# A change to a kernel

A Trainium2 kernel in raw Bass. Each change is traced through the code before it is run; then its result is given, and at the end why.

## The inputs

From the reference program:

~~~python
kernel_name = 'mk_gnn_resnorm_d2_gnn_r8_f70c3b'
~~~

The reference program's inputs, by name, type and shape:

~~~text
x: float32 [1250, 512]
src: int32 [21250]
dst: int32 [21250]
node_vec1: float32 [1250, 1]
L0_gnn_W1: float32 [512, 1024]
L0_gnn_b1: float32 [1024]
L0_gnn_W2: float32 [1024, 512]
L0_gnn_b2: float32 [512]
L0_gnn_eps: float32 [1]
L1_gnn_f_w1: float32 [64, 16]
L1_gnn_f_b1: float32 [16]
L1_gnn_f_w2: float32 [16, 16]
L1_gnn_f_b2: float32 [16]
L1_gnn_s1_w: float32 [4, 16, 512]
L1_gnn_s1_b: float32 [4, 512]
L1_gnn_b1_w: float32 [4, 16, 512]
L1_gnn_b1_b: float32 [4, 512]
L1_gnn_wq: float32 [4, 512, 512]
L1_gnn_bq: float32 [4, 512]
L1_gnn_wk: float32 [4, 512, 512]
L1_gnn_bk: float32 [4, 512]
L1_gnn_wv: float32 [4, 512, 512]
L1_gnn_bv: float32 [4, 512]
L1_gnn_wo: float32 [4, 512, 512]
L1_gnn_bo: float32 [4, 512]
L1_gnn_s2_w: float32 [4, 16, 512]
L1_gnn_s2_b: float32 [4, 512]
L1_gnn_b2_w: float32 [4, 16, 512]
L1_gnn_b2_b: float32 [4, 512]
L1_gnn_m_w1: float32 [4, 512, 512]
L1_gnn_m_b1: float32 [4, 512]
L1_gnn_m_w2: float32 [4, 512, 512]
L1_gnn_m_b2: float32 [4, 512]
~~~

## The kernel

This version passes the check below. Parts that the changes do not touch are left out, as marked.

~~~python
from contextlib import ExitStack
import numpy as np
import concourse.bass as bass
from concourse import mybir
ALU = mybir.AluOpType
ACT = mybir.ActivationFunctionType
AX = mybir.AxisListType
F32 = mybir.dt.float32
F32R = mybir.dt.float32r
BF16 = mybir.dt.bfloat16
F16 = mybir.dt.float16
I32 = mybir.dt.int32
P = 128
N = 1250
D = 512
# ... lines 16 to 18 left out
H = 4
KD = D // P
NT = -(-N // P)
NP = NT * P
ET = 125
NE = E // ET
# ... lines 25 to 29 left out
BANK = 512
# ... lines 31 to 34 left out
NG = NT // 2
UNITS = [(g, h, s) for g in range(NG) for h in range(H) for s in range(2)]
def rows(t):
    return min(P, N - t * P)
# ... lines 39 to 45 stand in the diff
def l0_jobs():
    jobs = [("XT", t, 0) for t in range(NT)]
    jobs += [("NB", m, g) for g in range(3) for m in range(KD)]
    jobs += [("H", m, g) for g in range(3) for m in range(H1 // P)]
    for job, step in ((("H", 0, 2), "C2"), (("H", 1, 1), "C1")):
# ... lines 51 to 55 left out
def turned_and_dense(product, dense, weights):
    jobs = []
    for i in range(NT + 1):
        mine = [(product, i, 0)] if i < NT else []
# ... lines 60 to 88 left out
    for gh in range(2):
# ... lines 90 to 94 left out
    def __init__(self, jobs, before=None):
        self.jobs, self.products, self.before = jobs, [], before
        first = before.next_bank if before else 0
        self.made, self.act_out, self.dve_out, self.bank = {}, {}, {}, {}
        made, act, dve = before.end if before else (0, 0, 0)
        for kind, a, b in jobs:
# ... lines 101 to 121 left out
        self.made, self.act, self.dve, self.block = made, act, dve, block
def gnn_kernel(nc, x_in, src, dst, noise, W1, b1, W2, b2, eps0, f_w1, f_b1, f_w2, f_b2, s1_w, s1_b,
# ... lines 124 to 133 left out
    U = len(UNITS)
    GH = NG * H
# ... lines 136 to 146 left out
    W_IN_BLOCK = {"WO": 3, "M1": 4, "M2": 5, "Q": 6, "K": 7, "V": 8}
# ... lines 148 to 151 left out
    def w_place(kind):
        return (W_IN_BLOCK[kind] + 1) % 2
# ... lines 154 to 159 stand in the diff
        def sb(name, shape, dt=F32):
            return ctx.enter_context(nc.sbuf_tensor(name, shape, dt))
        def sem(name):
# ... lines 163 to 181 stand in the diff
        offset = {}
        for name, size in SLAB:
            offset[name] = base
            base += size
        def at(part, plus, name, shape, dt=F32):
            return nc.alloc_sbuf_tensor_at(name, shape, dt, offset=offset[part] + plus)
        x = at("x", 0, "x", [P, NT, D])
# ... lines 189 to 215 stand in the diff
        x_high = at("w", 0, "x_high", [P, NT, D], F32R)
        x_low = at("x", 0, "x_low", [P, NT, D], F32R)
        mask_out = at("yp", 20480, "mask_out", [P, 2, NP])
        mask_log = at("yp", 30720, "mask_log", [P, 2, NP])
        hidden = at("kh", 0, "hidden", [P, H1 // P, N])
        w1_l0 = at("w", 20480, "w1_l0", [P, KD, H1])
        w2_l0 = at("w", 0, "w2_l0", [P, H1 // P, D])
# ... lines 223 to 237 left out
        earlier = at("yp", 24704, "earlier", [NT, NT])
# ... lines 239 to 244 left out
        ps = ctx.enter_context(nc.psum_tensor("ps", [P, 8, BANK], F32))
        ps_flat = ps[:].rearrange("p b c -> p (b c)")
        idx_in, x_in_s, small_in, noise_in = sem("idx_in"), sem("x_loaded"), sem("small_in"), sem("noise_in")
        w1_in, w2_in, b2_in = sem("w1_in"), sem("w2_in"), sem("b2_in")
        consts = sem("consts")
# ... lines 250 to 253 left out
        gap_ready, dst_hot_ready, minus_dst_ready = sem("dst_gap_ready"), sem("dst_hot_ready"), sem("minus_dst_ready")
        counts_out = sem("counts_out")
        cond_dve, cond_act = sem("cond_dve"), sem("cond_act")
        made = sem("product_made")
        act_out, dve_out = sem("copied_by_scalar"), sem("copied_by_vector")
        stat_s, mv_ready, rstd_ready, ve_s, biased = (
            sem("stats_made"), sem("mean_var_ready"), sem("rstd_ready"), sem("ve"), sem("bias_added"))
# ... lines 261 to 267 stand in the diff
        bqk_in, mb1_in, film_in = sem("bq_bk_in"), sem("m_b1_in"), sem("film_in")
        bv_in, bo_in, mb2_in = sem("bv_in"), sem("bo_in"), sem("m_b2_in")
        film_hi, film_ready = sem("film_high"), sem("film_ready")
        q_high, q_ready = sem("q_high"), sem("q_ready")
# ... lines 272 to 284 stand in the diff
            packed = eng.value_load(table[0:1, bass.ds(j, 1)], min_val=0, max_val=2 ** 24 - 1)
            first = eng.snap(packed & (QUADS_AT - 1)).with_bounds(min_val=0, max_val=NE - 1)
            quads = eng.snap((packed >> 8) & (BEFORE_AT // QUADS_AT - 1)).with_bounds(min_val=1, max_val=NE // HOT + 1)
            before = eng.snap(packed >> 14).with_bounds(min_val=0, max_val=NT * (NE // HOT + 1))
            return first, quads, before
        @block.sync
        def _(sp):
# ... lines 292 to 338 left out
                sp.wait_ge(l0_ready, t + 1)
                sp.dma_start(x_first[t * P:t * P + rows(t)], x[0:rows(t), t, :]).then_inc(x1_saved, 16)
# ... lines 341 to 346 stand in the diff
                load_mask(0)
# ... lines 348 to 353 stand in the diff
                sp.wait_ge(film_ready, 2 * i + 1)
# ... lines 355 to 366 stand in the diff
                    load_row(1, bo, i + 1, bo_in)
                    load_col(0, bq, i + 1, bqk_in)
# ... lines 369 to 373 left out
                if more:
                    sp.wait_ge(made, c.made + wo_m1.made["M1", KD - 1, 2])
                    load_w("Q", wq, i + 1)
                    sp.wait_ge(biased, i * 2 * NT + 2 * NT)
                    sp.wait_ge(h_ready, (i + 1) * 3 * KD)
                    load_row(2, m_b2, i + 1, mb2_in)
# ... lines 380 to 385 stand in the diff
            block_loads(last, False)
            sp.wait_ge(x1_saved, 16 * NT)
            for t in (*range(2, NT), 0, 1):
                if t == 2:
                    sp.wait_ge(summed, L * GH)
# ... lines 391 to 398 left out
        def _(pool):
            nc.gpsimd.memset(ident[:], 0.0).then_inc(consts, 1)
            nc.gpsimd.memset(half[:], -0.5).then_inc(consts, 1)
            nc.gpsimd.memset(edge[:, 0, :], -1.0).then_inc(consts, 1)
            nc.gpsimd.memset(edge[:, 1, :], -1.0).then_inc(consts, 1)
            pool.wait_ge(consts, 4)
            nc.gpsimd.affine_select(out=ident_r[:], in_=ident[:], compare_op=ALU.not_equal, fill=1.0, base=0,
                                    pattern=[[-1, P]], channel_multiplier=1).then_inc(consts, 1)
            nc.gpsimd.iota(iota_n[:], [[1, NP]], base=0, channel_multiplier=0,
                           allow_small_or_imprecise_dtypes=True).then_inc(consts, 1)
# ... lines 409 to 418 stand in the diff
                pool.sem_inc(passed)
                nc.gpsimd.tensor_scalar(ve[0:R, t:t + 1], mv[0:R, t, 1:2], EPS, None, ALU.add).then_inc(ve_s, 1)
                pool.wait_ge(ve_s, n + 1)
                nc.gpsimd.tensor_tensor(rstd[0:R, t:t + 1], ve[0:R, t:t + 1], half[0:R, :], ALU.pow).then_inc(rstd_ready, 1)
            def split_film(n):
                pool.wait_ge(film_in, (n + 1) * 12 * 16)
                pool.sem_inc(passed)
# ... lines 426 to 432 left out
            nc.gpsimd.affine_select(out=film_raw[0:32, 0:D], in_=film_raw[0:32, 0:D], compare_op=ALU.not_equal, fill=1.0,
                                    base=-17, pattern=[[0, D]], channel_multiplier=1).then_inc(padded, 1)
# ... lines 435 to 452 left out
            def add_bias(t, jl, c, row):
                R = rows(t)
                pool.wait_ge(dve_out, c.dve + jl.dve_out["FS", t, 0])
                nc.gpsimd.tensor_tensor(x[0:R, t, :], x[0:R, t, :], row_bias[0:R, row, :], ALU.add).then_inc(biased, 1)
            pool.wait_ge(x1_saved, 16 * NT)
# ... lines 458 to 463 stand in the diff
                nc.gpsimd.tensor_tensor(kh[:, 1, :, tile], q[:, :, tile], kh[:, 0, :, tile].bitcast(F32),
                                        ALU.subtract).then_inc(o_ready, 1)
            def pool_block(c, more):
# ... lines 467 to 472 stand in the diff
                for t in range(NT + 1):
                    if t + 2 < NT:
# ... lines 475 to 479 left out
                if more:
# ... lines 481 to 483 left out
                    for t in range(NT + 1):
                        if t < NT:
# ... lines 486 to 491 stand in the diff
            for t in (*range(2, NT), 0, 1):
                R = rows(t)
# ... lines 494 to 502 left out
        def _(act):
# ... lines 504 to 524 left out
            with act.Fori(0, NT // 2) as jj:
                for place in range(2):
                    j = act.snap(jj * 2 + place)
                    first, quads, before = edge_tiles(act, j)
# ... lines 529 to 557 left out
            def q_part(gh, i, queries_out=None):
                g, h = gh // H, gh % H
                wd = rows(2 * g) + rows(2 * g + 1)
                if gh < 2:
                    act.wait_ge(dve_out, queries_out)
                else:
                    act.wait_ge(scored, i * U + 2 * gh - 2)
                nc.scalar.copy(q_parts[:, gh % 2, 0, 0:wd], q[:, h, g * 2 * P:g * 2 * P + wd]).then_inc(q_high, 1)
            def split_head_outputs(t, i):
                R = rows(t)
                act.wait_ge(head_out, i * GH + (t // 2 + 1) * H)
                nc.scalar.copy(kh[:, 0, :, t * P:t * P + R], q[:, :, t * P:t * P + R]).then_inc(o_high, 1)
            def exp(u, i):
# ... lines 571 to 584 stand in the diff
                        q_part(a, c.block + 1, c.dve + jl.dve_out["Q", KD - 1, 2])
                    elif kind == "W":
# ... lines 587 to 589 left out
                        nc.scalar.copy(w[:, p, 0, :, :], w_raw[:, p, 1, :, :]).then_inc(w_high, 1)
# ... lines 591 to 593 left out
                    elif kind in ON_SCALAR:
                        act.wait_ge(made, c.made + jl.made[kind, a, b])
                        bank = ps[:, jl.bank[kind, a, b], :]
# ... lines 597 to 606 left out
                        else:
# ... lines 608 to 615 left out
                            act.wait_ge(act_out, c.act + jl.act_out[kind, a, b])
                            nc.scalar.copy(kh[:, 0, a, c0:c0 + cn], relu_out[:, n % 2, 0:cn]).then_inc(h_high, 1)
            def attention(c):
                i = c.block
                for u, (g, h, k) in enumerate(UNITS):
# ... lines 621 to 638 stand in the diff
                        nc.scalar.copy(w[:, p, 0, k, :], w_raw[:, p, 1, k, :]).then_inc(w_high, 1)
            products(qkv0, zero_now, 0)
# ... lines 641 to 648 left out
        def _(dve):
            step = [0]
            def chain(ins):
                step[0] += 1
                ins.then_inc(dv, 1)
                dve.wait_ge(dv, step[0])
# ... lines 655 to 732 left out
            def mask_tile(t):
# ... lines 734 to 738 left out
                nc.vector.tensor_scalar(mask_out[:, t % 2, :], counts[:, t, :], 0.5, NOTHING, ALU.is_lt,
                                        ALU.mult).then_inc(mask_dve, 1)
                dve.wait_ge(mask_dve, 2 * t + 2)
                dve.wait_ge(mask_ln, t + 1)
# ... lines 743 to 755 stand in the diff
                    chain(nc.vector.scalar_tensor_tensor(ph, kk, -part, ph, ALU.mult, ALU.add))
                nc.vector.tensor_scalar(emb[0:32, 0, :], ph, 3.1415925, -3.1415925, ALU.min, ALU.max).then_inc(cond_dve, 1)
                dve.wait_ge(cond_dve, 1)
                chain(nc.vector.scalar_tensor_tensor(kk, emb[0:32, 0, :], -1.0, emb[0:32, 0, :], ALU.mult, ALU.max))
                nc.vector.tensor_scalar(emb[0:32, 1, :], kk, -1.0, float(np.pi / 2), ALU.mult, ALU.add).then_inc(cond_dve, 1)
# ... lines 761 to 776 left out
            for kind, a, b in l0.jobs:
# ... lines 778 to 785 left out
                bank = ps[:, l0.bank[kind, a, b], :]
# ... lines 787 to 791 left out
                elif kind == "C1":
                    nc.vector.tensor_scalar(emb[0:16, 0, c0:c0 + cn], bank[0:16, 0:cn], f_bias[:, 0:1], None,
                                            ALU.add).then_inc(dve_out, 1)
                    if a == 2:
                        silu()
                else:
                    nc.vector.tensor_scalar(emb[0:16, 3, c0:c0 + cn], bank[0:16, 0:cn], f_bias[:, 1:2], None,
# ... lines 799 to 811 stand in the diff
                R = rows(t)
                if h == 0:
                    loads = MASK_PLACE.count(MASK_PLACE[t])
# ... lines 815 to 822 stand in the diff
                dve.wait_ge(masked, i * U + u + 1)
                nc.vector.tensor_scalar(small[0:R, u % 2, 1:2], small[0:R, u % 2, 0:1], -1.0, None,
                                        ALU.mult).then_inc(negm_s, 1)
            def head_output(gh, i):
# ... lines 827 to 835 stand in the diff
                    R = rows(a) if kind in ("Y", "N0", "T", "V", "WO", "M2") else P
                    if kind == "W":
# ... lines 838 to 843 left out
                    if kind == "AV":
                        head_output(GH - 1, c.block)
                        continue
                    if kind == "S0":
                        mask(0, c.block + 1)
                        continue
# ... lines 850 to 856 stand in the diff
                        nc.vector.tensor_scalar(x[0:R, a, :], x[0:R, a, :], mv[0:R, a, 0:1], rstd[0:R, a:a + 1],
                                                ALU.subtract, ALU.mult).then_inc(l0_ready, 1)
                        dve.wait_ge(l0_ready, a + 1)
# ... lines 860 to 866 stand in the diff
                        n = b * KD + a
                        dve.wait_ge(h_high, c.block * 3 * KD + n + 1)
                        nc.vector.tensor_tensor(kh[:, 1, a, c0:c0 + cn], relu_out[:, n % 2, 0:cn],
                                                kh[:, 0, a, c0:c0 + cn].bitcast(F32), ALU.subtract).then_inc(h_ready, 1)
# ... lines 871 to 880 left out
                    bank = ps[:, jl.bank[kind, a, b], :]
                    mine = c.dve + jl.dve_out[kind, a, b]
# ... lines 883 to 887 left out
                    elif kind == "Q":
# ... lines 889 to 891 left out
                        nc.vector.tensor_scalar(q[:, a, c0:c0 + cn], bank[:, 0:cn], col_bias[:, 0, a:a + 1],
                                                float(P ** -0.5), ALU.add, ALU.mult).then_inc(dve_out, 1)
                    elif kind == "K":
                        c0, cn = GROUPS[b]
                        nc.vector.scalar_tensor_tensor(kh[:, 1, a, c0:c0 + cn], bank[:, 0:cn], col_bias[:, 1, a:a + 1],
                                                       kh[:, 0, a, c0:c0 + cn].bitcast(F32), ALU.add,
                                                       ALU.subtract).then_inc(dve_out, 1)
# ... lines 899 to 906 stand in the diff
                        dve.wait_ge(dve_out, mine)
                        stats(a, y_stats(a))
                    else:
                        second = kind == "M2"
# ... lines 911 to 916 stand in the diff
                        dve.wait_ge(dve_out, mine)
                        stats(a, (2 * c.block + 2 + second) * NT + a)
                        if jl is m2_last and a >= 1:
# ... lines 920 to 925 left out
            def norm_tile(jl, c, n, a, n_next):
# ... lines 927 to 937 left out
                dve.wait_ge(made, c.made + jl.made["FB", a, 0])
                nc.vector.scalar_tensor_tensor(y[0:R, a % 3, :], y[0:R, a % 3, :], rstd[0:R, a:a + 1],
                                               ps[0:R, jl.bank["FB", a, 0], :], ALU.mult, ALU.add).then_inc(dve_out, 1)
                if n_next is not None:
                    stats_end(a + 1, n_next)
            def attention(c):
# ... lines 944 to 965 stand in the diff
                        nc.vector.tensor_tensor(w[:, p, 1, kk, :], w_raw[:, p, 1, kk, :], w[:, p, 0, kk, :].bitcast(F32),
                                                ALU.subtract).then_inc(w_ready, 1)
# ... lines 968 to 978 left out
        def _(pe):
            mm = nc.tensor.matmul
# ... lines 981 to 992 left out
            for a in range(2):
                nc.tensor.transpose(ps[0:NT, 2 + a, 0:P], span[:, a, :], ident[:])
                mine = nc.tensor.transpose(ps[0:NT, 2 + a, P:NE], span[0:NE - P, 2 + a, :], ident[0:NE - P, 0:NE - P])
# ... lines 996 to 999 left out
            def turn_x(t):
                R = rows(t)
                bank = bank_of(l0, ("XT", t, 0), zero_now)
# ... lines 1003 to 1059 left out
            for kind, a, b in l0.jobs:
                if kind in STEPS or kind in ("XT", "NB"):
                    continue
                bank = bank_of(l0, (kind, a, b), zero_now)
                if kind == "C1":
# ... lines 1065 to 1067 left out
                    mine = mm(bank[0:16, 0:cn], f_mats[0:64, 0:16], phase[0:64, 0, c0:c0 + cn], start=True, stop=True)
                elif kind == "C2":
                    pe.wait_ge(cond_dve, 4)
                    c0, cn = GROUPS[a]
                    mine = mm(bank[0:16, 0:cn], f_mats[0:16, 16:32], emb[0:16, 2, c0:c0 + cn], start=True, stop=True)
                elif kind == "H":
# ... lines 1074 to 1077 left out
                    for k in range(KD):
                        mine = mm(bank[:, 0:cn], w1_l0[:, k, a * P:(a + 1) * P], q[:, k, c0:c0 + cn],
# ... lines 1080 to 1082 left out
            def three_passes(to, left, right, first=True, final=True):
                for n, (a, b) in enumerate(PARTS):
                    mine = mm(to, left(a), right(b), start=first and n == 0, stop=final and n == 2)
                return mine
            def scores(u, i):
                g, h, k = UNITS[u]
                R = rows(2 * g + k)
                gh = u // 2
                if k == 0:
                    pe.wait_ge(q_ready, i * GH + gh + 1)
                if u >= 1:
                    pe.wait_ge(masked, i * U + u)
                for b, (c0, cn) in enumerate(((0, 512), (512, 512), (1024, 256))):
                    mine = three_passes(ps[0:R, b, 0:cn], lambda n: q_parts[:, gh % 2, n, k * P:k * P + R],
                                        lambda n: kh[:, n, h, c0:c0 + cn])
                mine.then_inc(scored, 1)
# ... lines 1099 to 1111 stand in the diff
                for kind, a, b in jl.jobs:
                    if kind == "AV":
                        for part in range(2):
# ... lines 1115 to 1121 stand in the diff
                    if kind == "WO" and a == 2:
                        pe.wait_ge(head_out, c.block * GH + GH)
                    bank = bank_of(jl, (kind, a, b), c)
                    if kind in ("FS", "FB"):
# ... lines 1126 to 1131 left out
                        mine = mm(bank[0:R, :], cond[:, a * P:a * P + R], film[:, c0:c0 + D], start=True, stop=True)
                    elif kind == "Y":
# ... lines 1134 to 1137 left out
                        for k in range(H1 // P):
                            mine = mm(bank[0:R, :], hidden[:, k, a * P:a * P + R], w2_l0[:, k, :], start=(k == 0),
                                      stop=(k == H1 // P - 1))
                    elif kind == "T":
                        R = rows(a)
                        pe.wait_ge(dve_out, c.dve + jl.dve_out["FB", a, 0])
                        for k in range(KD):
                            mine = nc.tensor.transpose(bank[:, k * P:k * P + R], y[0:R, a % 3, k * P:(k + 1) * P],
                                                       ident[0:R, 0:R])
                    elif kind in ("Q", "K", "M1"):
# ... lines 1148 to 1153 left out
                        for k in range(KD):
                            mine = three_passes(bank[:, 0:cn], lambda n: w[:, p, n, k, a * P:(a + 1) * P],
                                                lambda n: yT[:, n, k, c0:c0 + cn], k == 0, k == KD - 1)
                    else:
                        R = rows(a)
                        p = w_place(kind)
                        left = yT if kind == "V" else kh
# ... lines 1161 to 1166 left out
                        for k in range(KD):
                            mine = three_passes(bank[0:R, :], lambda n: left[:, n, k, a * P:a * P + R],
                                                lambda n: w[:, p, n, k, :], k == 0, k == KD - 1)
                    mine.then_inc(made, 1)
            def attention(c):
                i = c.block
                pe.wait_ge(dve_out, c.dve)
                for u, (g, h, k) in enumerate(UNITS):
                    R = rows(2 * g + k)
                    if u + 1 < U:
                        scores(u + 1, i)
# ... lines 1178 to 1194 stand in the diff
                attention(c)
                products(wo_m1, c, 2 * i + 1)
# ... lines 1197 to 1220 left out
~~~

## The check

Each version is built for the chip and then run in the instruction-level simulator with its race detector on. The run must end, and the outputs must be finite and agree with the reference within bounds. A version can fail by a data race, a semaphore race, a deadlock, NaN or inf, wrong values, a read of memory that it has not written, or a refusal by the build. The simulator fills memory that was never written with NaN and refuses most reads of bytes that still belong to an earlier tile.

## Change 1, to the kernel above

~~~diff
--- before.py
+++ after.py
@@ -39,7 +39,8 @@
 ON_SCALAR = ("XT", "H", "M1", "T", "K")
 ON_VECTOR = ("NB", "C1", "C2", "Y", "WO", "FS", "FB", "T", "M2", "Q", "K", "V")
 STEPS = ("W", "OS", "QP", "N0", "SIN", "EXP", "AV", "S0")
-MASK_PLACE = (0, 1, 2, 3, 4, 0, 2, 3, 4, 0)
+MASK_PLACE = (0, 1, 2, 3, 0, 2, 3, 0, 2, 3)
+HALVES = (range(0, NT // 2), range(NT // 2, NT))
 def after(jobs, job, step):
     n = jobs.index(job) + 1
     return jobs[:n] + [step] + jobs[n:]
@@ -154,6 +155,8 @@
     def w_loads(kind, block):
         c = W_IN_BLOCK[kind]
         return 3 * block + ((c + 1) // 2 if c % 2 else c // 2 + 1)
+    x_spill = nc.dram_tensor("x_spill", (NT * P, D), F32, kind="Internal").ap()
+    rec_dram = nc.dram_tensor("rec_dram", (2, 2 * P), F32, kind="Internal").ap()
     x_first = nc.dram_tensor("x_first", (NT * P, D), F32, kind="Internal").ap()
     mask_dram = nc.dram_tensor("mask_dram", (NT, P, NP), F32, kind="Internal").ap()
     with ExitStack() as ctx:
@@ -163,19 +166,21 @@
             return ctx.enter_context(nc.semaphore(name))
         ident_r = sb("ident", [P, P], F32R)
         ident = ident_r[:].bitcast(F32)
-        rep = sb("rep", [P, P])
+        freq = sb("freq", [32, 2])
         stat6 = sb("stat6", [P, NT, 6])
         mv = sb("mv", [P, NT, 2])
         rstd = sb("rstd", [P, NT])
         ve = sb("ve", [P, NT])
         half = sb("half", [P, 1])
+        minus_one = sb("minus_one", [P, 1])
         small = sb("small", [P, 2, 4])
+        rec = sb("rec", [P, 2, 2])
         eps1 = sb("eps1", [P, 1])
         table = sb("table", [1, NT + 1], I32)
         col_bias = sb("col_bias", [P, 3, KD])
         l0_bias = sb("l0_bias", [P, H1 // P])
         f_bias = sb("f_bias", [16, 2])
-        SLAB = [("x", 20480), ("cond", 5024), ("q", 20480), ("kh", 40960), ("v", 20480), ("yp", 40960), ("q_parts", 4096), ("s_first", 5120),
+        SLAB = [("x", 20480), ("v_low", 5120), ("cond", 5024), ("q", 20480), ("kh", 40960), ("v", 20480), ("yp", 40960), ("q_parts", 4096),
                 ("w", 32768), ("y", 6144), ("film", 4096), ("film_raw", 4096), ("row_bias", 6144)]
         base = -(-nc.sbuf_base // 32) * 32
         sb("slab", [P, sum(n for _, n in SLAB) // 4 + 8])
@@ -189,27 +194,34 @@
         cond = at("cond", 0, "cond", [96, N], F32R)
         q = at("q", 0, "q", [P, KD, N])
         kh = at("kh", 0, "kh", [P, 2, KD, NP], F32R)
-        v = at("v", 0, "v", [P, NT, D])
+        v = at("v", 0, "v", [P, NT, D], F32R)
+        v_low = at("x", 5120, "v_low", [P, NT, D], F32R)
+        v_sum = at("x", 5120, "v_sum", [P, NT, D])
         yT = at("yp", 0, "yT", [P, 2, KD, NP], F32R)
-        pT = at("yp", 0, "pT", [P, 2, NT + 1, 2 * P])
+        pT = at("yp", 0, "pT", [P, 2, NT + NT // 2, 2 * P], F32R)
         masks = [at("y", 0, "mask_y", [P, NP]), at("w", 0, "mask_w", [P, NP])] + [
-            at("yp", 22528 + 5120 * n, f"mask_{n}", [P, NP]) for n in range(3)]
+            at("yp", 30720 + 5120 * n, f"mask_{n}", [P, NP]) for n in range(2)]
         q_parts = at("q_parts", 0, "q_parts", [P, 2, 2, 2 * P], F32R)
         w = at("w", 0, "w", [P, 2, 2, KD, D], F32R)
         w_raw = at("w", 0, "w_raw", [P, 2, 2, KD, D])
         s = at("w", 16384, "s", [P, 2 * NP + 8])
-        masked_s = at("w", 26656, "masked_s", [P, NP])
-        s_first = at("s_first", 0, "s_first", [P, NP])
+        masked_s = at("w", 16384, "masked_s", [P, 2, NP])
+        s_first = at("x", 0, "s_first", [P, NP])
+        rep = at("w", 26688, "rep", [P, 2, 2 * P])
         def s_of(u):
             n = u % 2
             return s[0:rows(n + 2 * UNITS[u][0]), n * NP:(n + 1) * NP] if u else s_first[:]
         def masked_of(u):
-            return masked_s[0:rows(u % 2 + 2 * UNITS[u][0]), :] if u else s_first[:]
+            n = u % 2
+            return masked_s[0:rows(n + 2 * UNITS[u][0]), n, :] if u else s_first[:]
+        def turned_places(gh, half):
+            first = HALVES[half][0]
+            return slice(first + half * (gh % 2) * (NT // 2), first + half * (gh % 2) * (NT // 2) + NT // 2)
         y = at("y", 0, "y", [P, 3, D])
         film = at("film", 0, "film", [96, 2 * D], F32R)
         film_raw = at("film_raw", 0, "film_raw_t", [96, 2 * D])
         row_bias = at("row_bias", 0, "row_bias_t", [P, 3, D])
-        relu_out = v[:, 0:2, :]
+        relu_out = at("v", 0, "relu_out", [P, 2, D])
         counts = at("kh", 0, "counts", [P, NT, NP])
         phase = at("yp", 20480, "phase", [64, 2, N])
         xT = at("q", 0, "xT", [P, KD, N])
@@ -261,7 +273,7 @@
         x_high_done, x_split, x_whole = sem("x_high"), sem("x_split"), sem("x_whole_again")
         l0_twice, l0_ready = sem("x_twice"), sem("l0_normed")
         mask_ln, mask_dve, mask_ready, mask_saved = sem("mask_ln"), sem("mask_dve"), sem("mask_ready"), [sem(f"mask_saved_{n}") for n in range(2)]
-        mask_in = [sem(f"mask_in_{n}") for n in range(5)]
+        mask_in = [sem(f"mask_in_{n}") for n in range(4)]
         padded, tails_clear = sem("padding_cleared"), sem("tails_clear")
         w_in = [sem("w_in_first"), sem("w_in_second")]
         w_high, w_ready = sem("w_high"), sem("w_ready")
@@ -272,13 +284,15 @@
         o_high, o_ready = sem("o_high"), sem("o_ready")
         h_high, h_ready = sem("h_high"), sem("h_ready")
         scored, masked, negm_s, exp_done = sem("scored"), sem("masked"), sem("neg_max"), sem("exp_done")
-        den_s, rep_ready = sem("denominator"), sem("reciprocal_spread")
-        turned, pT_out, summed, head_out = sem("turned"), sem("weights_out"), sem("summed"), sem("head_out")
+        den_s, rec_ready, rec_saved, rep_in = sem("denominator"), sem("reciprocal"), sem("reciprocal_saved"), sem("reciprocal_spread")
+        v_high, v_ready = sem("v_high"), sem("v_ready")
+        x_spilled, x_back = sem("x_spilled"), [sem(f"x_back_{t}") for t in range(NT)]
+        turned, p_high, p_ready, summed, head_out = sem("turned"), sem("weights_high"), sem("weights_ready"), sem("summed"), sem("head_out")
         x1_saved, x1_in, x1_late, added, y_out, out_s = sem("x1_saved"), sem("x1_in"), sem("x1_late"), sem("x1_added"), sem("y_out"), sem("out_written")
         passed = sem("passed_waits")
         block = ctx.enter_context(nc.Block())
         EXACT = 4096
-        CONSTS = 11
+        CONSTS = 12
         QUADS_AT, BEFORE_AT = 2 ** 8, 2 ** 14
         TILES_DONE = 13
         def edge_tiles(eng, j):
@@ -341,6 +355,12 @@
             load_w("K", wk, 0)
             def load_mask(t):
                 sp.dma_start(masks[MASK_PLACE[t]][:], mask_dram[t]).then_inc(mask_in[MASK_PLACE[t]], 16)
+            def spill_x(i):
+                for t in range(NT):
+                    sp.wait_ge(biased, i * 2 * NT + t + 1)
+                    sp.dma_start(x_spill[t * P:t * P + rows(t)], x[0:rows(t), t, :]).then_inc(x_spilled, 16)
+            def reload_x(t):
+                sp.dma_start(x[0:rows(t), t, :], x_spill[t * P:t * P + rows(t)]).then_inc(x_back[t], 16)
             def attention_loads(jl, c, i):
                 sp.wait_ge(made, c.made + jl.made["Q", KD - 1, 2])
                 load_w("V", wv, i)
@@ -348,6 +368,7 @@
                 sp.wait_ge(made, c.made + jl.made["K", KD - 1, 2])
                 load_w("WO", wo, i)
                 load_mask(1)
+            spill_x(0)
             attention_loads(qkv0, zero_now, 0)
             def block_loads(c, more):
                 i = c.block
@@ -355,12 +376,19 @@
                 load_film(i, s2_w, s2_b, b2_w, b2_b)
                 sp.wait_ge(made, c.made)
                 for t in range(2, NT):
-                    if t >= 5:
+                    if t == 4:
+                        sp.wait_ge(turned, i * U + 1)
+                        reload_x(0)
+                        reload_x(1)
+                    if t >= 4:
                         old = max(n for n in range(t) if MASK_PLACE[n] == MASK_PLACE[t])
                         sp.wait_ge(masked, i * U + UNITS.index((old // 2, H - 1, old % 2)) + 1)
                     load_mask(t)
                 sp.wait_ge(turned, i * U + U)
                 load_w("M1", m_w1, i)
+                sp.wait_ge(summed, i * GH + GH)
+                for t in range(2, NT):
+                    reload_x(t)
                 if more:
                     sp.wait_ge(biased, i * 2 * NT + NT)
                     load_row(0, bv, i + 1, bv_in)
@@ -380,6 +408,7 @@
                     load_col(2, m_b1, i + 1, mb1_in)
                     sp.wait_ge(made, c.made + m2_qkv.made["M2", NT - 1, 0])
                     load_w("K", wk, i + 1)
+                    spill_x(i + 1)
                     attention_loads(m2_qkv, c, i + 1)
             with sp.Fori(0, L - 1) as i:
                 block_loads(now(i, sp), True)
@@ -409,10 +438,11 @@
             nc.gpsimd.iota(tl_i32[:], [[1, NE]], base=0, channel_multiplier=0).then_inc(consts, 1)
             nc.gpsimd.iota(edge_of_i[:], [[P, 2]], base=0, channel_multiplier=P).then_inc(consts, 1)
             nc.gpsimd.memset(earlier[:], 1.0).then_inc(consts, 1)
-            pool.wait_ge(consts, CONSTS - 2)
+            pool.wait_ge(consts, CONSTS - 3)
             nc.gpsimd.affine_select(out=earlier[:], in_=earlier[:], compare_op=ALU.is_gt, fill=0.0, base=0,
                                     pattern=[[1, NT]], channel_multiplier=-1).then_inc(consts, 1)
-            nc.gpsimd.iota(rep[0:32, 0:1].bitcast(I32), [[0, 1]], base=1, channel_multiplier=1).then_inc(consts, 1)
+            nc.gpsimd.memset(minus_one[:], -1.0).then_inc(consts, 1)
+            nc.gpsimd.iota(freq[:, 0:1].bitcast(I32), [[0, 1]], base=1, channel_multiplier=1).then_inc(consts, 1)
             def rstd_of(t, n):
                 R = rows(t)
                 pool.wait_ge(mv_ready, n + 1)
@@ -458,6 +488,41 @@
             pool.wait_ge(bo_in, 16)
             for t in range(NT):
                 add_bias(t, qkv0, zero_now, 1)
+            def q_part(gh, i):
+                g, h = gh // H, gh % H
+                wd = rows(2 * g) + rows(2 * g + 1)
+                pool.wait_ge(q_high, i * GH + gh + 1)
+                nc.gpsimd.tensor_tensor(q_parts[:, gh % 2, 1, 0:wd], q[:, h, g * 2 * P:g * 2 * P + wd],
+                                        q_parts[:, gh % 2, 0, 0:wd].bitcast(F32), ALU.subtract).then_inc(q_ready, 1)
+            def reciprocals(gh, i):
+                g = gh // H
+                for k in range(2):
+                    R = rows(2 * g + k)
+                    pool.wait_ge(exp_done, i * U + 2 * gh + k + 1)
+                    pool.sem_inc(passed)
+                    nc.gpsimd.tensor_scalar(small[0:R, k, 3:4], small[0:R, k, 2:3], 0.5, None, ALU.max).then_inc(den_s, 1)
+                    pool.wait_ge(den_s, i * U + 2 * gh + k + 1)
+                    nc.gpsimd.tensor_tensor(rec[0:R, gh % 2, k:k + 1], small[0:R, k, 3:4], minus_one[0:R, :],
+                                            ALU.pow).then_inc(rec_ready, 1)
+                    pool.wait_ge(rec_ready, i * U + 2 * gh + k + 1)
+                    pool.sem_inc(passed)
+                    nc.gpsimd.dma_start(rec_dram[gh % 2, k * P:k * P + R].rearrange("(p o) -> p o", o=1),
+                                        rec[0:R, gh % 2, k:k + 1]).then_inc(rec_saved, 16)
+            def spread_reciprocals(gh, i):
+                g = gh // H
+                wd = rows(2 * g) + rows(2 * g + 1)
+                pool.wait_ge(rec_saved, (i * GH + gh + 1) * 32)
+                pool.sem_inc(passed)
+                if gh >= 2:
+                    pool.wait_ge(head_out, i * GH + gh - 1)
+                pool.sem_inc(passed)
+                nc.gpsimd.dma_start(rep[:, gh % 2, 0:wd], rec_dram[gh % 2:gh % 2 + 1, 0:wd].broadcast_to([P, wd])).then_inc(rep_in, 16)
+            def pool_attention(i):
+                for gh in range(GH):
+                    reciprocals(gh, i)
+                    if gh + 2 < GH:
+                        q_part(gh + 2, i)
+                    spread_reciprocals(gh, i)
             def split_head_outputs(t, i):
                 tile = slice(t * P, t * P + rows(t))
                 pool.wait_ge(o_high, i * NT + t + 1)
@@ -467,6 +532,7 @@
                 i = c.block
                 pool.wait_ge(made, c.made)
                 split_film(2 * i + 1)
+                pool_attention(i)
                 pool.wait_ge(mb2_in, i * 16 + 16)
                 split_head_outputs(0, i)
                 split_head_outputs(1, i)
@@ -486,6 +552,10 @@
                             rstd_of(t, (2 * i + 3) * NT + t)
                         if t >= 1:
                             add_bias(t - 1, m2_qkv, c, 1)
+                    for gh in range(2):
+                        q_part(gh, i + 1)
+            for gh in range(2):
+                q_part(gh, 0)
             with pool.Fori(0, L - 1) as i:
                 pool_block(now(i, pool), True)
             pool_block(last, False)
@@ -571,14 +641,17 @@
                 g, h, k = UNITS[u]
                 R = rows(2 * g + k)
                 act.wait_ge(negm_s, i * U + u + 1)
-                if u >= 3:
-                    act.wait_ge(turned, i * U + u - 1)
+                if u >= 2:
+                    act.wait_ge(rec_ready, i * U + u - 1)
                 act.sem_inc(passed)
                 to = s_first[:] if u == 0 else s[0:R, bass.ds(p_place + (u % 2) * NP, NP)]
                 nc.scalar.activation(to, masked_of(u), ACT.Exp, bias=small[0:R, u % 2, 1:2],
                                      accum_out=small[0:R, u % 2, 2:3]).then_inc(exp_done, 1)
             def products(jl, c, norm):
                 for kind, a, b in jl.jobs:
+                    if kind == "V":
+                        act.wait_ge(dve_out, c.dve + jl.dve_out[kind, a, b])
+                        nc.scalar.copy(v[0:rows(a), a, :], v_sum[0:rows(a), a, :]).then_inc(v_high, 1)
                     if kind == "S0":
                         exp(0, c.block + 1)
                     if kind == "QP":
@@ -621,18 +694,18 @@
                     gh = u // 2
                     if k == 1 and gh + 2 < GH:
                         q_part(gh + 2, i)
+                    R = rows(2 * g + k)
+                    act.wait_ge(turned, i * U + u + 1)
+                    turn = ps_flat[:, 3 * BANK:3 * BANK + NT * P].rearrange("p (t r) -> p t r", r=P)
+                    for half, tiles in enumerate(HALVES):
+                        nc.scalar.copy(pT[:, 0, turned_places(gh, half), k * P:k * P + R],
+                                       turn[:, tiles[0]:tiles[-1] + 1, 0:R]).then_inc(p_high, 1)
                     if u + 1 < U:
                         exp(u + 1, i)
                     if u == U - 1:
                         act.wait_ge(scored, i * U + U)
                         split_head_outputs(0, i)
                         split_head_outputs(1, i)
-                    R = rows(2 * g + k)
-                    act.wait_ge(turned, i * U + u + 1)
-                    if gh >= 2 and k == 0:
-                        act.wait_ge(head_out, i * GH + gh - 1)
-                    turn = ps_flat[:, 3 * BANK:3 * BANK + (NT + 1) * P].rearrange("p (t r) -> p t r", r=P)
-                    nc.scalar.copy(pT[:, gh % 2, :, k * P:k * P + R], turn[:, :, 0:R]).then_inc(pT_out, 1)
                     if 0 <= u - U // 2 < KD:
                         p, k = w_place("WO"), u - U // 2
                         act.wait_ge(w_in[p], w_loads("WO", i) * 16)
@@ -743,13 +816,13 @@
                 nc.vector.tensor_tensor(mask_out[:, t % 2, :], mask_out[:, t % 2, :], mask_log[:, t % 2, :],
                                         ALU.add).then_inc(mask_ready, 1)
             def noise_phases():
-                freq = rep[0:32, 1:2]
-                chain(nc.vector.tensor_copy(freq, rep[0:32, 0:1].bitcast(I32)))
-                chain(nc.vector.tensor_scalar(freq, freq, float(np.float32(2.0 * np.pi / 16)), None, ALU.mult))
+                step_of = freq[:, 1:2]
+                chain(nc.vector.tensor_copy(step_of, freq[:, 0:1].bitcast(I32)))
+                chain(nc.vector.tensor_scalar(step_of, step_of, float(np.float32(2.0 * np.pi / 16)), None, ALU.mult))
                 dve.wait_ge(noise_in, 16)
                 dve.wait_ge(made, l0.made["NB", KD - 1, 2])
                 ph, kk = phase[0:32, 0, :], phase[0:32, 1, :]
-                chain(nc.vector.tensor_scalar(ph, ph, freq, None, ALU.mult))
+                chain(nc.vector.tensor_scalar(ph, ph, step_of, None, ALU.mult))
                 chain(nc.vector.tensor_scalar(kk, ph, float(1.0 / (2.0 * np.pi)), ROUND, ALU.mult, ALU.add))
                 chain(nc.vector.tensor_scalar(kk, kk, ROUND, None, ALU.subtract))
                 for part in TWO_PI:
@@ -799,13 +872,22 @@
                                             ALU.add).then_inc(dve_out, 1)
                     if a == 2:
                         condition_parts()
-            nc.vector.memset(v[:, NT - 1, :], 0.0).then_inc(tails_clear, 1)
-            def q_part(gh, i):
-                g, h = gh // H, gh % H
-                wd = rows(2 * g) + rows(2 * g + 1)
-                dve.wait_ge(q_high, i * GH + gh + 1)
-                nc.vector.tensor_tensor(q_parts[:, gh % 2, 1, 0:wd], q[:, h, g * 2 * P:g * 2 * P + wd],
-                                        q_parts[:, gh % 2, 0, 0:wd].bitcast(F32), ALU.subtract).then_inc(q_ready, 1)
+            nc.vector.memset(v[:, NT - 1, :].bitcast(F32), 0.0).then_inc(tails_clear, 1)
+            nc.vector.memset(v_low[:, NT - 1, :].bitcast(F32), 0.0).then_inc(tails_clear, 1)
+            def v_low_part(t, i):
+                dve.wait_ge(v_high, i * NT + t + 1)
+                R = rows(t)
+                nc.vector.tensor_tensor(v_low[0:R, t, :], v_sum[0:R, t, :], v[0:R, t, :].bitcast(F32),
+                                        ALU.subtract).then_inc(v_ready, 1)
+            def weights_low(u, i):
+                gh, k = u // 2, u % 2
+                R = rows(2 * (gh // H) + k)
+                turn = ps_flat[:, 3 * BANK:3 * BANK + NT * P].rearrange("p (t r) -> p t r", r=P)
+                for half, tiles in enumerate(HALVES):
+                    places = turned_places(gh, half)
+                    dve.wait_ge(p_high, (i * U + u) * 2 + half + 1)
+                    nc.vector.tensor_tensor(pT[:, 1, places, k * P:k * P + R], turn[:, tiles[0]:tiles[-1] + 1, 0:R],
+                                            pT[:, 0, places, k * P:k * P + R].bitcast(F32), ALU.subtract).then_inc(p_ready, 1)
             def mask(u, i):
                 g, h, k = UNITS[u]
                 t = 2 * g + k
@@ -815,8 +897,8 @@
                     nth = MASK_PLACE[:t + 1].count(MASK_PLACE[t])
                     dve.wait_ge(mask_in[MASK_PLACE[t]], i * 16 * loads + 16 * nth)
                 dve.wait_ge(scored, i * U + u + 1)
-                if u >= 1:
-                    dve.wait_ge(exp_done, i * U + u)
+                if u >= 2:
+                    dve.wait_ge(turned, i * U + u - 1)
                 dve.sem_inc(passed)
                 nc.vector.tensor_tensor_reduce(masked_of(u), ps_flat[0:R, 0:NP], masks[MASK_PLACE[t]][0:R, :],
                                                1.0, LOWEST, ALU.add, ALU.max, small[0:R, u % 2, 0:1]).then_inc(masked, 1)
@@ -827,9 +909,9 @@
                 g, h = gh // H, gh % H
                 wd = rows(2 * g) + rows(2 * g + 1)
                 dve.wait_ge(summed, i * GH + gh + 1)
-                dve.wait_ge(pT_out, i * U + 2 * gh + 2)
+                dve.wait_ge(rep_in, (i * GH + gh + 1) * 16)
                 nc.vector.tensor_tensor(q[:, h, g * 2 * P:g * 2 * P + wd], ps[:, 6 + gh % 2, 0:wd],
-                                        pT[:, gh % 2, NT, 0:wd], ALU.mult).then_inc(head_out, 1)
+                                        rep[:, gh % 2, 0:wd], ALU.mult).then_inc(head_out, 1)
             def products(jl, c, norm):
                 before = (norm + 1) * NT
                 for kind, a, b in jl.jobs:
@@ -850,7 +932,6 @@
                     if kind == "OS":
                         continue
                     if kind == "QP":
-                        q_part(a, c.block + 1)
                         continue
                     if kind == "N0":
                         dve.wait_ge(rstd_ready, y_stats(a) + 1)
@@ -860,7 +941,7 @@
                         stats(a, n0_stats(a))
                         if a == NT - 1:
                             nc.vector.memset(kh[:, :, :, N:NP].bitcast(F32), 0.0).then_inc(tails_clear, 1)
-                            dve.wait_ge(tails_clear, 2)
+                            dve.wait_ge(tails_clear, 3)
                         continue
                     if kind == "M1":
                         c0, cn = GROUPS[b]
@@ -899,8 +980,11 @@
                     elif kind == "V":
                         if a == 0:
                             dve.wait_ge(bv_in, c.block * 16 + 32)
-                        nc.vector.tensor_tensor(v[0:R, a, :], bank[0:R, :], row_bias[0:R, 0, :],
+                            dve.wait_ge(x_spilled, (c.block + 2) * NT * 16)
+                        nc.vector.tensor_tensor(v_sum[0:R, a, :], bank[0:R, :], row_bias[0:R, 0, :],
                                                 ALU.add).then_inc(dve_out, 1)
+                        if a >= 1:
+                            v_low_part(a - 1, c.block + 1)
                     elif kind == "Y":
                         dve.wait_ge(l0_twice, 2 * a + 2)
                         nc.vector.tensor_tensor(x[0:R, a, :], bank[0:R, :], x[0:R, a, :], ALU.add).then_inc(dve_out, 1)
@@ -911,6 +995,8 @@
                         if jl is m2_last:
                             dve.wait_ge(added, (a - 2) % NT + 1)
                         dve.wait_ge(biased, (2 * c.block + second) * NT + a + 1)
+                        if not second:
+                            dve.wait_ge(x_back[a], c.block * 16 + 16)
                         nc.vector.tensor_tensor(x[0:R, a, :], bank[0:R, :], x[0:R, a, :], ALU.add).then_inc(dve_out, 1)
                         if jl is not m2_last and a >= 1:
                             continue
@@ -944,22 +1030,13 @@
                 i = c.block
                 for u, (g, h, k) in enumerate(UNITS):
                     R = rows(2 * g + k)
-                    dve.wait_ge(exp_done, i * U + u + 1)
-                    nc.vector.tensor_scalar(small[0:R, u % 2, 2:3], small[0:R, u % 2, 2:3], 0.5, None,
-                                            ALU.max).then_inc(den_s, 1)
-                    dve.wait_ge(den_s, (i * U + u) * 2 + 1)
-                    nc.vector.reciprocal(small[0:R, u % 2, 3:4], small[0:R, u % 2, 2:3]).then_inc(den_s, 1)
-                    dve.wait_ge(den_s, (i * U + u) * 2 + 2)
-                    if u >= 1:
-                        dve.wait_ge(turned, i * U + u)
-                    nc.vector.tensor_scalar(rep[0:R, :], ident[0:R, :], 0.0, small[0:R, u % 2, 3:4], ALU.mult,
-                                            ALU.add).then_inc(rep_ready, 1)
                     if u + 1 < U:
                         mask(u + 1, i)
-                    if k == 1 and u // 2 + 2 < GH:
-                        q_part(u // 2 + 2, i)
+                    if u == 0:
+                        v_low_part(NT - 1, i)
                     if k == 1 and u >= 2:
                         head_output(u // 2 - 1, i)
+                    weights_low(u, i)
                     if 1 <= u - U // 2 <= KD:
                         p, kk = w_place("WO"), u - U // 2 - 1
                         dve.wait_ge(w_high, w_parts("WO", i) - KD + 1 + kk)
@@ -1099,13 +1176,21 @@
             def weigh(gh, part, i):
                 g, h = gh // H, gh % H
                 wd = rows(2 * g) + rows(2 * g + 1)
+                weights = (i * U + 2 * gh + 1) * 2 + part + 1
+                pe.wait_ge(p_high, weights)
                 if part == 0:
-                    pe.wait_ge(pT_out, i * U + 2 * gh + 2)
+                    if gh == 0:
+                        pe.wait_ge(v_ready, i * NT + NT)
                     if gh >= 2:
                         pe.wait_ge(head_out, i * GH + gh - 1)
-                for t in range(5 * part, 5 * part + 5):
-                    mine = mm(ps[:, 6 + gh % 2, 0:wd], v[:, t, h * P:(h + 1) * P], pT[:, gh % 2, t, 0:wd],
-                              start=(t == 0), stop=(t == NT - 1))
+                place = turned_places(gh, part).start - HALVES[part][0]
+                for n, (a, b) in enumerate(((1, 0), (0, 0), (0, 1))):
+                    if b == 1:
+                        pe.wait_ge(p_ready, weights)
+                    for t in HALVES[part]:
+                        left = (v, v_low)[a][:, t, h * P:(h + 1) * P]
+                        mine = mm(ps[:, 6 + gh % 2, 0:wd], left, pT[:, b, place + t, 0:wd], start=(n == 0 and t == 0),
+                                  stop=(n == 2 and t == NT - 1))
                 if part == 1:
                     mine.then_inc(summed, 1)
             def products(jl, c, norm):
@@ -1115,7 +1200,7 @@
                             weigh(GH - 1, part, c.block)
                     if kind == "S0":
                         pe.wait_ge(dve_out, c.dve + jl.dve_out["V", NT - 4, 0])
-                        pe.wait_ge(tails_clear, 2)
+                        pe.wait_ge(tails_clear, 3)
                         scores(0, c.block + 1)
                     if kind in STEPS:
                         continue
@@ -1178,17 +1263,17 @@
                     if u >= 2:
                         weigh(u // 2 - 1, k, i)
                     pe.wait_ge(exp_done, i * U + u + 1)
-                    pe.wait_ge(rep_ready, i * U + u + 1)
-                    if u >= 1:
-                        pe.wait_ge(pT_out, i * U + u)
                     turn = ps_flat[:, 3 * BANK:]
-                    for t in range(NT):
-                        if u:
-                            nc.tensor.transpose(turn[:, t * P:t * P + R].bitcast(F32R),
-                                                s_of(u)[:, t * P:(t + 1) * P].bitcast(F32R), ident_r[0:R, 0:R])
-                        else:
-                            nc.tensor.transpose(turn[:, t * P:t * P + R], s_of(u)[:, t * P:(t + 1) * P], ident[0:R, 0:R])
-                    nc.tensor.transpose(turn[:, NT * P:NT * P + R], rep[0:R, :], ident[0:R, 0:R]).then_inc(turned, 1)
+                    for half, tiles in enumerate(HALVES):
+                        if u >= 1:
+                            pe.wait_ge(p_ready, (i * U + u - 1) * 2 + half + 1)
+                        for t in tiles:
+                            if u:
+                                mine = nc.tensor.transpose(turn[:, t * P:t * P + R].bitcast(F32R),
+                                                           s_of(u)[:, t * P:(t + 1) * P].bitcast(F32R), ident_r[0:R, 0:R])
+                            else:
+                                mine = nc.tensor.transpose(turn[:, t * P:t * P + R], s_of(u)[:, t * P:(t + 1) * P], ident[0:R, 0:R])
+                    mine.then_inc(turned, 1)
             products(qkv0, zero_now, 0)
             with pe.Fori(0, L - 1) as i:
                 c = now(i, pe)
~~~

### Trace

1. Hunks in order.
   - `MASK_PLACE` now uses four places, and `HALVES` splits the ten key tiles 0–4 and 5–9.
   - `x_spill` and `rec_dram` are new DRAM tensors.
   - `rep` leaves its own allocation. `freq`, `minus_one` and `rec` are new. The slab swaps `s_first` for a 5120-byte `v_low` tail.
   - `v` becomes F32R. `v_low` and `v_sum` alias at x+5120, and `s_first` is at x+0. `pT` gets high and low parts, `masked_s` lies over `s`, and `rep` is at w+26688.
   - New semaphores are added and `CONSTS` is 12.
   - SP spills and reloads x.
   - Pool takes over `q_part` and the reciprocals, which it spreads by DMA.
   - ACT copies V and two halves of `pT`. DVE forms the low parts.
   - PE weighs in three passes and transposes by halves.

2. Space. The slab total is unchanged. `rep` gave back 512 bytes; the new tensors take 8, 4 and 16. `pT` is 2·15·256·4 = 30720 bytes, and masks 2 and 3 sit at 30720 and 35840, ending at 40960. `v_low` covers 5120–25600 of the joined 20480+5120 bytes. Everything fits.

3. Is x safely emptied before `s_first` and `v_sum` overwrite it? `spill_x(i)` waits `biased, i * 2 * NT + t + 1`. Initially `add_bias` gives 10, and each block adds 20, so tile t of the next spill is 20(i+1)+t+1, as written. DVE waits `x_spilled, (c.block + 2) * NT * 16` at V tile 0: with block −1 that is 160, one whole spill. The S0 mask follows it on DVE. Reload of tiles 0 and 1 (bytes 0–4096) waits for unit 0 to be turned; tiles 2 and up wait for `summed, i * GH + GH`. WO waits `x_back[a]`. Closed.

4. Tails. The `v_low` tile 9 tail lies at 23552–25600, past x's 20480, so no reload touches it. The three `tails_clear` increments (v, v_low, kh) match the wait for 3.

5. `v_low_part`: DVE writes `v_sum`, ACT waits `dve_out` and copies to `v`, DVE waits `v_high` and subtracts in place. Tiles 0–8 run in products and tile 9 at u=0; PE waits for `i * NT + NT`. The S0 step sits at one place in the same job list for ACT and DVE, so no cycle appears there.

6. Masks. t=4 takes place 0 after unit 6, needed at unit 16; t=5 takes place 2 after unit 14, needed at 17; t=6 after 15, needed at 24; t=7 after 22, needed at 25; t=8 after 23, needed at 32; t=9 after 30, needed at 33. SP can meet all of these.

7. Is there a cycle in attention? At u=3, PE does scores(4) (needs masked 4), weigh(0,1), then transposes after `p_ready` of unit 2. DVE does mask(4) (needs turned 3), `head_output(0)` (needs summed 1, `rep_in` 16), then `weights_low(3)`. ACT does q_part(3), copies after turned 4, then exp(4), which needs `rec_ready` 3, unit 2. Pool reaches unit 2 after q_part(2), spread(0), and both reciprocals of gh 0. At the end, spread(19) waits for head_out 18, given on DVE at u=37. No cycle.

8. Do the PSUM accesses of the halves share a bank? The turn area begins at bank 3 with 128 columns per tile, so bank 3 holds tiles 0–3, bank 4 tiles 4–7, bank 5 tiles 8–9. `HALVES` cuts between tiles 4 and 5, inside bank 4. ACT makes half 0, increments `p_high` to 1 (u=0), then goes straight to half 1, reading tiles 5–9 from banks 4 and 5. DVE's half 0 waits only `p_high, (i * U + u) * 2 + half + 1` = 1, then reads `turn[:, 0:5]`, whose tile 4 is in bank 4. ACT and DVE can therefore read bank 4 on all partitions together. The Trainium skill's PSUM page states that ScalarE and VectorE on one bank and quadrant collide, read against read included.

9. The stronger form is a write against a read. PE at u=1, half 0, waits `p_ready, (i * U + u - 1) * 2 + half + 1` = 1, the finish of DVE's half 0 of unit 0. It then transposes tiles 0–4, tile 4 into bank 4. DVE meanwhile proceeds to half 1 of unit 0, reading tiles 5–9, with 5–7 in bank 4. PE's wait for `p_ready` 2 comes only before its own half 1. PE does need exp_done of unit 1; that comes from ACT's exp(1), which follows ACT's copies, not DVE's half 1. Nothing orders PE's tile 4 write after DVE's half 1 read. The addresses are disjoint but the bank is shared, and the same page asks for guarding by bank. The removed waits on `pT_out` guarded the whole area. This recurs for every unit.

10. `rec_dram` reuse: Pool's `reciprocals(2)` writes row 0 by DMA after exp_done 5, while `spread_reciprocals(0, i)` reads row 0 by DMA. The read's completion is `rep_in` 16, awaited only by DVE `head_output(0)`, which comes after mask(4). exp(4) needs mask(4), not head_output(0). Pool's spread(1) waits only `rec_saved` 64. So the later write is not ordered after the earlier read; both are on the Pool queue, and the DMA page says nothing orders DMAs across the 16 engines.

11. `rep` at w+26688 to 28736 against M1: `w_place("M1")` = (4+1)%2 = 1, and its raw half `w_raw[:, 1, 1]` spans 24576–32768. SP loads M1 on `turned, i * U + U`, but `head_output(19)` reads `rep` in the later AV step, after weigh(19). `load_w`'s body is left out; the call's printed wait does not cover the read. DMA writes over `rep` while it is still to be read, which is a race, with wrong products if the load lands early.

12. Weighing. Three faults all lack an ordering: bank 4 between PE, ACT and DVE from the first attention units, `rec_dram` from gh 2, and `rep` against the M1 load at the end of the block. The bank conflict is met first, and no deadlock or unwritten read was found ahead of it. The forecast is a data race.

Verdict before the run: it fails with a data race (chance of passing: 4 in 100).

### Result

The version failed with a data race.

~~~text
PsumBankConflict: PSUM bank conflict (core 0): DVE READ(ps) and the earlier Activation READ(ps) both use PSUM bank 4, partitions 0-31, and nothing orders them: the earlier instruction is Activation instruction #246 and engine DVE is only synchronized with Activation instructions through #245.
Prior Instruction I-2652 : ACT TensorCopy out=[dt.float32r@pT_57_set+1280:[[7680, 128], [256, 5], [1, 128]]] in=[dt.float32@ps_set+2176:[[4096, 128], [1, 640]]]  update:S[weights_high]++1
Current Instruction I-4694 : DVE TensorTensor wait:S[weights_high]>=R[DVE_tmp_4691] out=[dt.float32r@pT_57_set+3840:[[7680, 128], [256, 5], [1, 128]]] in=[dt.float32@ps_set+1536:[[4096, 128], [1, 640]], dt.float32@pT_57_set:[[7680, 128], [256, 5], [1, 128]]] op=AluOpType.subtract  update:S[weights_ready]++1
~~~

## Trying a fix

Steps 8 and 9 found it: Activation #246 copies half 1 from `ps` column 2176, tile 5, while DVE reads from 1536 through tile 4, both in bank 4. `HALVES` must split on a bank edge. Steps 10 and 11 name the DMA orderings also mended here.

~~~diff
--- before.py
+++ after.py
@@ -41,5 +41,5 @@
 STEPS = ("W", "OS", "QP", "N0", "SIN", "EXP", "AV", "S0")
 MASK_PLACE = (0, 1, 2, 3, 0, 2, 3, 0, 2, 3)
-HALVES = (range(0, NT // 2), range(NT // 2, NT))
+HALVES = (range(0, 8), range(8, NT))
 def after(jobs, job, step):
     n = jobs.index(job) + 1
@@ -217,5 +217,7 @@
         def turned_places(gh, half):
             first = HALVES[half][0]
-            return slice(first + half * (gh % 2) * (NT // 2), first + half * (gh % 2) * (NT // 2) + NT // 2)
+            size = len(HALVES[half])
+            first += half * (gh % 2) * size
+            return slice(first, first + size)
         y = at("y", 0, "y", [P, 3, D])
         film = at("film", 0, "film", [96, 2 * D], F32R)
@@ -386,4 +388,5 @@
                     load_mask(t)
                 sp.wait_ge(turned, i * U + U)
+                sp.wait_ge(head_out, i * GH + GH)
                 load_w("M1", m_w1, i)
                 sp.wait_ge(summed, i * GH + GH)
@@ -514,4 +517,6 @@
                 pool.wait_ge(rec_saved, (i * GH + gh + 1) * 32)
                 pool.sem_inc(passed)
+                if gh >= 1:
+                    pool.wait_ge(rep_in, (i * GH + gh) * 16)
                 if gh >= 2:
                     pool.wait_ge(head_out, i * GH + gh - 1)
~~~

Tiles 0–7 fill banks 3 and 4, tiles 8–9 bank 5; `pT` needs 8 + 2·2 = 12 of its 15 places. The `rep_in` wait orders each spread after the previous one, hence the next-but-one `rec_dram` write too. M1 waits for the last `rep` read. Its `head_out` needs no later SP load in the printed lines. Hidden faults in left-out code remain the risk. Chance of passing: 73 in 100.

The patched version passed the check.

The run reported nothing left unordered on bank 4 on the paths it executed; the patched version was not run on a chip. The 8 and 2 split cures the fault at its source. It gives up overlap: PE's first transposes of a unit wait until DVE has read eight tiles, not five, and the M1 load waits for the last `head_out`. The `rep_in` and `head_out` waits were not tested alone, so the run does not prove them needed.

## Why change 1 failed

The deciding rule, on the Trainium skill's PSUM page, is that two engines must be ordered per bank and quadrant, reads against reads included.

Before the change only ACT read the turned tiles, in one copy, and PE waited for `pT_out` before it wrote the area again. DVE had no read there.

A chip could be harmed wherever the two reads overlap in time. The page measured ScalarE-read with VectorE-read as raising `PSUM_COLLISION`, and colliding readers mostly get wrong data.

The trace in hindsight. The forecast before the first run was right, and step 8 decided it.

The failing run left steps 9, 10 and 11 open, as it stopped at the first conflict. Step 9's PE write against DVE's half 1 read follows from the same cut, and the patched version's split on a bank edge removes it. Step 10, and step 12 where it counts `rec_dram` as a fault, go too far. The two DMAs of `reciprocals(1)` are issued after `spread_reciprocals(0, i)` on the same Pool queue, and a DMA issued from Pool posts an increment on each of the 16 engines. Within one ring a later write, such as that increment, comes after an earlier read. So `rec_saved` 64, which spread(1) awaits before `reciprocals(2)` is issued, already follows the reads of spread(0). The added `rep_in` wait states that order directly. Step 11 leans on `load_w`, whose body is left out; the patched version puts the `head_out` wait ahead of the call. No run shows whether the simulator would have reported step 11 alone.

To carry over. When a PSUM area is split into halves handed between engines by separate counts, compute where the cut falls against the 512-float banks: two engines that access disjoint columns of one bank in the same quadrant at the same time still collide, even read against read.
